# A change to a kernel

A Trainium2 kernel in Tile for eight cores. Each change is traced through the code before it is run; then its result is given, and at the end why.

## The inputs

From the reference program:

~~~python
kernel_name = 'mk_adj_preln_d1_adj_256_d006ec'
_drawn_inputs = setup_float32
def setup_float32(seed: int = 0):
    np.random.seed(seed)
    _w = jnp.asarray
    def _rec_inputs():
        import jax
        import jax.numpy as jnp
        _gk = jax.random.key(0)
        x = -0.000929 + 1 * jax.random.normal(jax.random.fold_in(_gk, 1), (8192, 256), jnp.float32)
        _a = jax.random.bernoulli(jax.random.fold_in(_gk, 2), 0.00390625, (8192, 8192))
        _a = jnp.logical_or(_a, jnp.swapaxes(_a, -1, -2))
        _a = jnp.logical_or(_a, jnp.eye(8192, dtype=bool))
        _af = _a.astype(jnp.float32)
        _af = _af * jax.random.uniform(jax.random.fold_in(_gk, 3), (8192, 8192), jnp.float32, 0.05, 1)
        adj = _af
        return x, adj
    x, adj = _rec_inputs()
    def _L0_gnn_setup():
        import jax, jax.numpy as jnp
        import numpy as np
        N = 4096
        IN = 256
        H = 8
        D = 32
        ALPHA = 0.2
        key = jax.random.key(0)
        ks = jax.random.split(key, 9)
        xav = lambda k, sh: jax.random.normal(k, sh, jnp.float32) * np.float32(np.sqrt(2.0 / (sh[0] + sh[-1])))
        return {'x': jax.random.normal(ks[0], (N, IN), jnp.float32), 'adj_matrix': jax.random.uniform(ks[1], (N, N), jnp.float32), 'W': xav(ks[2], (H * D, IN)), 'We': xav(ks[3], (H, 1)), 'be': jnp.zeros((H,), jnp.float32), 'a_src': xav(ks[4], (H, D)), 'a_dst': xav(ks[5], (H, D)), 'Wr': xav(ks[6], (H * D, IN)), 'br': jnp.zeros((H * D,), jnp.float32)}
    _L0_gnn_all = _L0_gnn_setup()
    _L0_gnn_in = {k: v for k, v in _L0_gnn_all.items() if k in ('W', 'We', 'be', 'a_src', 'a_dst', 'Wr', 'br', )}
    del _L0_gnn_all
    return {
        "x": x,
        "adj": adj,
        "L0_gnn_W": _L0_gnn_in["W"],
        "L0_gnn_We": _L0_gnn_in["We"],
        "L0_gnn_be": _L0_gnn_in["be"],
        "L0_gnn_a_src": _L0_gnn_in["a_src"],
        "L0_gnn_a_dst": _L0_gnn_in["a_dst"],
        "L0_gnn_Wr": _L0_gnn_in["Wr"],
        "L0_gnn_br": _L0_gnn_in["br"],
    }
def setup_float32(seed=0):
    import zlib
    import numpy as np
    out = dict(_drawn_inputs(seed))
    spreads = {'L0_gnn_be': (0.0, 0.8), 'L0_gnn_br': (0.0, 0.1)}
    factors = {'L0_gnn_We': 4.996, 'L0_gnn_a_src': 3.188}
    for name, (base, spread) in spreads.items():
        noise = np.random.default_rng([zlib.crc32(name.encode()), seed]).standard_normal(out[name].shape)
        drawn = base * np.exp(spread * noise) if base else spread * noise
        out[name] = jnp.asarray(drawn.astype(out[name].dtype))
    for name, factor in factors.items():
        out[name] = (out[name] * factor).astype(out[name].dtype)
    return out
def setup_inputs():
    return {k: jnp.asarray(v).astype(jnp.bfloat16) for k, v in setup_float32(0).items()}
~~~

## The kernel

This version passes the check below.

~~~python
import numpy as np
import ml_dtypes
import concourse.bass as bass
from concourse import mybir
from concourse.kernels.custom_comms.mesh import tile_mesh_allgather_device
BF = mybir.dt.bfloat16
F32 = mybir.dt.float32
U16 = mybir.dt.uint16
U32 = mybir.dt.uint32
I32 = mybir.dt.int32
A = mybir.AluOpType
AF = mybir.ActivationFunctionType
AX = mybir.AxisListType
H, D, C, NI, P = 8, 32, 256, 8, 128
NL = 12
GRP_T = [(0, 1), (2, 3), (4, 5), (6,), (7,)]
GRP = [0, 0, 1, 1, 2, 2, 3, 4]
FG = 2
RW = 272
TOFF = 264
KC = 2048
GROUP = [list(range(8))]
def input_shard_spec():
    s = ("core_a", "core_b", "hbm")
    return {"x": (s, None), "adj": (s, None)}
def kernel(tc, ins, outs):
    nc = tc.nc
    x, adj = ins["x"], ins["adj"]
    W, We, be = ins["L0_gnn_W"], ins["L0_gnn_We"], ins["L0_gnn_be"]
    a_src, a_dst = ins["L0_gnn_a_src"], ins["L0_gnn_a_dst"]
    Wr, br = ins["L0_gnn_Wr"], ins["L0_gnn_br"]
    out = outs[0]
    bf = ml_dtypes.bfloat16
    def rows(ap, s, r):
        return ap[s * 512:(s + 1) * 512, :].rearrange("(p r) c -> r p c", r=4)[r]
    with tc.sbuf_pool(name="const", bufs=1) as cp:
        ident = cp.tile([P, P], BF, name="ident")
        nc.sync.dma_start(ident[:], nc.inline_tensor(np.eye(P).astype(bf), name="c_ident")[:, :])
        blk = np.zeros((P, 2, H), np.float32)
        for t in range(2):
            for p in range(P):
                blk[p, t, (t * P + p) // D] = 1
        blkc = cp.tile([P, 2, H], BF, name="blkc")
        nc.scalar.dma_start(blkc[:], nc.inline_tensor(blk.astype(bf), name="c_blk")[:, :, :])
        ones1 = cp.tile([1, P], BF, name="ones1")
        nc.vector.memset(ones1[:], 1.0)
        wew = cp.tile([P, H], BF, name="wew")
        nc.sync.dma_start(wew[:], We[:, :].rearrange("h o -> o h").to_broadcast([P, H]))
        beb = cp.tile([P, H], BF, name="beb")
        nc.sync.dma_start(beb[:], be[:].unsqueeze(0).to_broadcast([P, H]))
        brr = cp.tile([1, C], BF, name="brr")
        nc.sync.dma_start(brr[:], br[:].unsqueeze(0))
        sres = cp.tile([P, NI, H], F32, name="sres")
        resid = cp.tile([P, NI, C], BF, name="resid")
        HT = cp.tile([P, 16, 4, RW], BF, name="HT")
        key = [cp.tile([P, KC], F32, name=f"key{c}") for c in range(8192 // KC)]
        for c, k in enumerate(key):
            nc.gpsimd.iota(k[:].bitcast(I32), [[1, KC]], base=c * KC, channel_multiplier=0)
        lkall = cp.tile([P, NI, 16], F32, name="lkall")
        f8all = cp.tile([P, NI, 8], F32, name="f8all")
        onesc = cp.tile([P, 1], BF, name="onesc")
        nc.vector.memset(onesc[:], 1.0)
        zero = cp.tile([P, H, 33], BF, name="zero")
        nc.vector.memset(zero[:], 0.0)
        wkey = cp.tile([P, P], F32, name="wkey")
        nc.gpsimd.iota(wkey[:].bitcast(I32), [[1, P]], base=0, channel_multiplier=0)
        def const(name, arr, dt):
            t = cp.tile(list(arr.shape), dt, name=name)
            nc.gpsimd.dma_start(t[:], nc.inline_tensor(arr, name="c_" + name)[tuple([slice(None)] * arr.ndim)])
            return t
        pi = np.arange(P)
        jrev = const("jrev", np.eye(P)[::-1].astype(bf), BF)
        selw = np.zeros((P, 8, P), np.float32)
        for e in range(8):
            for l in range(4):
                cc, g = np.arange(l * 32, l * 32 + 32), np.arange(32)
                selw[e * 4 + l, e, cc] = 1
                selw[32 + l * 8 + e, e, cc] = -(31 - 2 * g)
                selw[64 + l * 8 + e, e, cc] = -1
                selw[96, e, cc] = -(g * g // 16 * 16)
                selw[97, e, cc] = -(g * g % 16)
        selw = const("selw", selw.astype(bf), BF)
        gcol = const("gcol", (pi % 32)[:, None].astype(np.float32), F32)
        OHs = cp.tile([P, 4, 4, 8, P], BF, name="OHs")
        rq = [cp.tile([P, 4, H, P], BF, name=f"rq{k}") for k in range(2)]
        segw = const("segw", np.repeat(np.arange(1, 65, dtype=np.float32)[None], P, 0), F32)
        rowb = const("rowb", np.stack([((it // 4) * 512 + pi * 4 + it % 4) * 64.0 - 1 for it in range(NI)], 1).astype(np.float32), F32)
        shl = cp.tile([P, NI, H], BF, name="shl")
        wd = cp.tile([P, H, P], BF, name="wd")
        for h in range(H):
            nc.vector.tensor_tensor(wd[:, h, :], ident[:], wew[:, h:h + 1].to_broadcast([P, P]), A.mult)
        adjw = adj[:, :].rearrange("r (s w) -> (r s) w", w=P)
        with tc.tile_pool(name="dr", bufs=1, space=bass.MemoryType.DRAM) as dr, \
                tc.sbuf_pool(name="wa", bufs=2) as wa:
            NC = 8192 // KC
            T = [{} for _ in range(NI)]
            def hi(ap, n):
                return ap.bitcast(BF).rearrange("p (e t) -> p e t", t=2)[:, :, 1]
            def lo(ap):
                return ap.bitcast(U16).rearrange("p (e t) -> p e t", t=2)[:, :, 0]
            def a_load(it):
                T[it]["at"] = []
                for c in range(NC):
                    at = wa.tile([P, KC], BF, name="at", bufs=4)
                    (nc.scalar if it == 2 else nc.sync).dma_start(at[:], rows(adj, it // 4, it % 4)[:, c * KC:(c + 1) * KC])
                    T[it]["at"].append(at)
            def a_key(it, c):
                nc.gpsimd.tensor_copy(hi(key[c][:], KC), T[it]["at"][c][:])
            def a_max(it, s):
                if s == 0:
                    T[it]["cand"] = wa.tile([P, 64, 8], F32, name="cand", bufs=1)
                c, o = divmod(s * P, KC)
                nc.vector.max(T[it]["cand"][:, s, :], key[c][:, o:o + P])
            def a_win(it):
                t = T[it]
                cand = t["cand"]
                fl = wa.tile([P, 64], F32, name="fl")
                nc.vector.scalar_tensor_tensor(
                    fl[:], cand[:].bitcast(BF).rearrange("p s (e t) -> p s e t", t=2)[:, :, 7, 1], 0.0, segw[:], A.is_gt, A.mult)
                f8 = f8all[:, it, :]
                nc.vector.max(f8, fl[:])
                sg = wa.tile([P, 1], F32, name="sg")
                nc.vector.tensor_scalar(sg[:], f8all[:, it, 0:1], 1.0, None, A.max)
                wix = wa.tile([P, 1], U32, name="wix")
                nc.vector.tensor_tensor(wix[:], sg[:], rowb[:, it:it + 1], A.add)
                so = wa.tile([P, 1], F32, name="so")
                nc.vector.tensor_scalar(so[:], sg[:], 1.0, 128.0, A.subtract, A.mult)
                win = wa.tile([P, P], BF, name="win")
                nc.gpsimd.indirect_dma_start(win[:], None, adjw, bass.IndirectOffsetOnAxis(ap=wix[:], axis=0))
                t["so"], t["win"] = so, win
                t["mk"] = wa.tile([P, P], F32, name="mk")
                t["cand2"] = wa.tile([P, 520], F32, name="cand2", bufs=1)
            def a_merge(it, s):
                t = T[it]
                cs = t["cand"][:, s * 4:(s + 1) * 4, :].rearrange("p a e -> p (a e)")
                m8 = t["mk"][:, s * 8:(s + 1) * 8]
                nc.vector.max(m8, cs)
                nc.vector.match_replace(t["cand2"][:, s * 32:(s + 1) * 32], m8, cs, 0.0)
            def a_left(it):
                t = T[it]
                nc.vector.tensor_copy(hi(wkey[:], P), t["win"][:])
                w8 = wa.tile([P, 8], F32, name="w8")
                nc.vector.max(w8[:], wkey[:])
                wk2 = wa.tile([P, P], F32, name="wk2")
                nc.vector.match_replace(wk2[:], w8[:], wkey[:], 0.0)
                c2 = t["cand2"][:, 512:520]
                nc.vector.max(c2, wk2[:])
                nc.vector.tensor_scalar(lo(c2), lo(c2), t["so"][:, 0:1], None, A.add)
                nc.vector.tensor_copy(f8all[:, it, 2:3], hi(c2, 8)[:, 7:8])
                lk = lkall[:, it, :]
                nc.vector.max(lk[:, 0:8], t["cand2"][:])
                nc.vector.match_replace(t["cand2"][:], lk[:, 0:8], t["cand2"][:], 0.0)
                nc.vector.max(lk[:, 8:16], t["cand2"][:])
                t["lk"] = lk[:, 0:NL]
            with tc.sbuf_pool(name="pro", bufs=1) as pr, \
                    tc.tile_pool(name="prps", bufs=2, space=bass.MemoryType.PSUM) as pp:
                xs = pr.tile([P, NI, C], BF, name="xs")
                for it in range(NI):
                    (nc.sync, nc.scalar)[it % 2].dma_start(
                        xs[:, it, :], rows(x, it // 4, it % 4))
                wsb = pr.tile([P, 2, C], BF, name="wsb")
                nc.sync.dma_start(wsb[:], W[:, :].rearrange("(t p) c -> p t c", p=P))
                wrsb = pr.tile([P, 2, C], BF, name="wrsb")
                nc.scalar.dma_start(wrsb[:], Wr[:, :].rearrange("(t p) c -> p t c", p=P))
                acol = pr.tile([P, 2, 2], BF, name="acol")
                nc.sync.dma_start(acol[:, :, 0:1], a_dst[:, :].rearrange("(t h) d -> (h d) t", t=2).unsqueeze(2))
                nc.scalar.dma_start(acol[:, :, 1:2], a_src[:, :].rearrange("(t h) d -> (h d) t", t=2).unsqueeze(2))
                a_load(0)
                for c in range(NC):
                    if c < 2:
                        nc.scalar.activation(hi(key[c][:], KC), T[0]["at"][c][:], AF.Copy)
                    else:
                        a_key(0, c)
                rw = pr.tile([P, 2, C + 32], BF, name="rw")
                wrT = pr.tile([P, 2, C], BF, name="wrT")
                for src, dst in ((wsb, rw), (wrsb, wrT)):
                    pt = pp.tile([P, 2, C], BF, name="pt", tag="pt")
                    for ch in range(2):
                        for t in range(2):
                            nc.tensor.transpose(pt[:, ch, t * P:(t + 1) * P], src[:, t, ch * P:(ch + 1) * P], ident[:])
                    nc.vector.tensor_copy(dst[:, :, 0:C], pt[:])
                Am = pr.tile([P, 2, 2, H], BF, name="Am")
                for t in range(2):
                    for k in range(2):
                        nc.vector.tensor_tensor(Am[:, t, k, :], blkc[:, t, :],
                                                acol[:, t, k:k + 1].to_broadcast([P, H]), A.mult)
                for ch in range(2):
                    pa = pp.tile([P, 16], F32, name="pa")
                    for t in range(2):
                        nc.tensor.matmul(pa[:], wsb[:, t, ch * P:(ch + 1) * P], Am[:, t], start=t == 0, stop=t == 1)
                    nc.vector.tensor_copy(rw[:, ch, C:C + 16], pa[:])
                    nc.vector.tensor_tensor(rw[:, ch, C + 16:C + 32], pa[:], rw[:, ch, C:C + 16], A.subtract)
                st = pr.tile([P, NI, 6], F32, name="st")
                mv = pr.tile([P, NI, 2], F32, name="mv")
                rs = pr.tile([P, NI], F32, name="rs")
                nb = pr.tile([P, NI], F32, name="nb")
                for g in range(2):
                    for it in range(g * 4, g * 4 + 4):
                        nc.vector.bn_stats(st[:, it, :], xs[:, it, :])
                        nc.vector.bn_aggr(mv[:, it, :], st[:, it, :])
                    gs = slice(g * 4, g * 4 + 4)
                    nc.vector.tensor_scalar(rs[:, gs], mv[:, gs, 1], 1e-5, None, A.add)
                    nc.scalar.activation(rs[:, gs], rs[:, gs], AF.Sqrt)
                    nc.vector.reciprocal(rs[:, gs], rs[:, gs])
                    nc.vector.scalar_tensor_tensor(nb[:, gs], mv[:, gs, 0], -1.0, rs[:, gs], A.mult, A.mult)
                mine = pr.tile([P, NI, RW], BF, name="mine")
                h0T = pr.tile([P, 2, NI, P], BF, name="h0T")
                nc.vector.memset(mine[:, :, 0:264].rearrange("p i (h e) -> p i h e", h=H)[:, :, :, D:D + 1], 1.0)
                for it in range(NI):
                    h0 = pr.tile([P, C], BF, name="h0", bufs=3)
                    nc.scalar.activation(h0[:], xs[:, it, :], AF.Relu, bias=nb[:, it:it + 1], scale=rs[:, it:it + 1])
                    pt = pp.tile([P, 2, P], BF, name="ph", tag="pt")
                    for ch in range(2):
                        nc.tensor.transpose(pt[:, ch, :], h0[:, ch * P:(ch + 1) * P], ident[:])
                    nc.vector.tensor_copy(h0T[:, :, it, :], pt[:])
                    ph = pp.tile([P, C + 32], F32, name="phh")
                    for ch in range(2):
                        nc.tensor.matmul(ph[:], h0T[:, ch, it, :], rw[:, ch, :], start=ch == 0, stop=ch == 1)
                    nc.scalar.activation(mine[:, it, 0:264].rearrange("p (h e) -> p h e", h=H)[:, :, 0:D],
                                         ph[:, 0:C].rearrange("p (h d) -> p h d", h=H), AF.Copy)
                    sv = pr.tile([P, 16], F32, name="sv", bufs=2)
                    nc.vector.tensor_copy(sv[:], ph[:, C + 16:C + 32])
                    nc.vector.tensor_tensor(sv[:], sv[:], ph[:, C:C + 16], A.add)
                    nc.vector.tensor_copy(mine[:, it, TOFF:TOFF + H], sv[:, 0:8])
                    nc.vector.tensor_tensor(sres[:, it, :], sv[:, 8:16], beb[:], A.add)
                    if it % 4 == 3:
                        g = it // 4
                        tile_mesh_allgather_device(
                            tc, HT[:].rearrange("p (R s) r c -> s p R (r c)", R=8)[g],
                            mine[:, g * 4:g * 4 + 4, :].rearrange("p i c -> p (i c)"), "R p f -> S p R f", replica_groups=GROUP)
                        if g == 0:
                            nc.gpsimd.memset(rq[0][96:P].rearrange("p q h n -> p (q h n)").bitcast(I32), 0x3F803F80)
                for it in range(NI):
                    pq = pp.tile([P, C], F32, name="pq", tag="pa")
                    for ch in range(2):
                        nc.tensor.matmul(pq[:], h0T[:, ch, it, :], wrT[:, ch, :], start=ch == 0, stop=False)
                    nc.tensor.matmul(pq[:], ident[:], xs[:, it, :], start=False, stop=False)
                    nc.tensor.matmul(pq[:], ones1[:], brr[:], start=False, stop=True)
                    nc.scalar.activation(resid[:, it, :], pq[:], AF.Copy)
            nc.gpsimd.memset(OHs[:].rearrange("p l q e n -> p (l q e n)").bitcast(F32), 0.0)
            nc.gpsimd.memset(rq[1][96:P].rearrange("p q h n -> p (q h n)").bitcast(I32), 0x3F803F80)
            nc.vector.tensor_copy(shl[:], sres[:])
            tab = dr.tile([8192, RW], BF, name="tab")
            for s in range(64):
                a_max(0, s)
            a_load(1)
            for c in range(NC):
                nc.scalar.activation(hi(key[c][:], KC), T[1]["at"][c][:], AF.Copy)
            for s in (0, 2, 4, 6, 8, 10, 12, 14, 1, 3, 5, 7, 9, 11, 13, 15):
                nc.scalar.dma_start(tab[s * 512:(s + 1) * 512, :].rearrange("(p r) c -> p r c", r=4), HT[:, s])
            psx = tc.tile_pool(name="ps", bufs=1, space=bass.MemoryType.PSUM)
            ps = psx.__enter__()
            wkx = tc.sbuf_pool(name="wk", bufs=2, reuse_waits="tile")
            wk = wkx.__enter__()
            def b_bits(it):
                t = T[it]
                mlo = lo(t["mk"][:])
                t1 = wk.tile([P, P], U16, name="t1")
                t2 = wk.tile([P, P], U16, name="t2")
                t3 = wk.tile([P, P], U16, name="t3")
                tg = wk.tile([P, 2, 4, 4, 8], BF, name="tg")
                nc.vector.tensor_scalar(t1[:], mlo, 5, 12, A.logical_shift_right, A.bitwise_and)
                nc.vector.tensor_scalar(t2[:], mlo, 3, None, A.bitwise_and)
                nc.vector.tensor_scalar(t3[:], mlo, 2, 31, A.logical_shift_right, A.bitwise_and)
                nc.vector.tensor_tensor(t1[:], t1[:], t2[:], A.add)
                nc.vector.tensor_copy(tg[:, 0].rearrange("p q l e -> p q e l"), t1[:].rearrange("p (q e l) -> p q e l", q=4, l=4))
                nc.vector.tensor_copy(tg[:, 1].rearrange("p q l e -> p q e l"), t3[:].rearrange("p (q e l) -> p q e l", q=4, l=4))
                t["tg"] = tg
                t["mb"] = wk.tile([P, P], BF, name="mb")
                nc.vector.tensor_scalar(t["mb"][:], hi(t["mk"][:], P), 0.0, -1e30, A.is_le, A.mult)
            def b_lix(it):
                t = T[it]
                t["lix"] = wk.tile([P, NL], U32, name="lix")
                nc.vector.tensor_copy(t["lix"][:], lo(t["lk"]))
                t["lmb"] = wk.tile([P, NL], F32, name="lmb")
                nc.vector.tensor_scalar(t["lmb"][:], hi(t["lk"], NL), 0.0, -1e30, A.is_le, A.mult)
            def b_tr(it):
                pg = ps.tile([P, 2, P], F32, name="pg", tag=f"po{(it + 1) % 2}", bufs=1)
                for k, m_ in ((0, jrev), (1, ident)):
                    nc.tensor.matmul(pg[:, k, :], T[it]["tg"][:, k].rearrange("p q l e -> p (q l e)"), m_[:],
                                     start=True, stop=True, skip_group_check=True)
                T[it]["pg"] = pg
            def b_pack(it):
                t = T[it]
                pg = t["pg"]
                pk = wk.tile([P, 32], F32, name="pk")
                pku = wk.tile([P, 32], U16, name="pku")
                pv = pg[:, 0, :].rearrange("p (e n) -> p e n", n=4)
                gT = wk.tile([P, 2, P], BF, name="gT")
                nc.vector.tensor_copy(gT[:, 0, :], pg[:, 1, :])
                nc.vector.scalar_tensor_tensor(gT[:, 1, :], gT[:, 0, :], -31.0, gT[:, 0, :], A.add, A.mult)
                nc.vector.tensor_scalar(pk[:], pv[:, :, 3], 16.0, None, A.mult)
                nc.vector.tensor_tensor(pk[:], pk[:], pv[:, :, 2], A.add)
                nc.vector.scalar_tensor_tensor(pk[:], pk[:], 16.0, pv[:, :, 1], A.mult, A.add)
                nc.vector.scalar_tensor_tensor(pku[:], pk[:], 16.0, pv[:, :, 0], A.mult, A.add)
                tgd = dr.tile([P, 32], U16, name="tgd", bufs=2)
                gd = dr.tile([2, P, P], BF, name="gd", bufs=2)
                nc.sync.dma_start(gd[:, :, :].rearrange("k p n -> p k n"), gT[:])
                nc.sync.dma_start(tgd[:, :], pku[:])
                t["tgd"], t["gd"] = tgd, gd
            def b_bcast(it):
                t = T[it]
                tagB = wk.tile([P, 4, 8, 32], U16, name="tagB", bufs=3)
                gB = wk.tile([P, 4, 8, P], BF, name="gB", bufs=1)
                for l in range(4):
                    nc.sync.dma_start(gB[l * 32:(l + 1) * 32], t["gd"][0].rearrange("(q l e) n -> l q (e n)", l=4, e=8)[l].unsqueeze(0).to_broadcast([32, 4, 8 * P]))
                for l in range(4):
                    nc.sync.dma_start(tagB[l * 32:(l + 1) * 32], t["tgd"][:, :].rearrange("(q l e) n -> l q (e n)", l=4, e=8)[l].unsqueeze(0).to_broadcast([32, 4, 256]))
                t["tagB"], t["gB"] = tagB, gB
            def b_rq(it):
                t = T[it]
                rqt = rq[it % 2]
                for k in range(2):
                    for q in range(4):
                        nc.sync.dma_start(rqt[32 + 32 * k:64 + 32 * k, q], t["gd"][k, q * 32:(q + 1) * 32, :].unsqueeze(1).to_broadcast([32, H, P]))
            def b_px(it):
                t = T[it]
                t["y"] = wk.tile([P, 128 + NL, H], F32, name="y", bufs=1)
                t["px"] = [ps.tile([P, 64, H], F32, name=f"px{b}", tag=f"px{b}", bufs=1) for b in range(2)]
            def b_px2(it, b, k):
                t = T[it]
                mhi = hi(t["mk"][:], P)
                px = t["px"][b]
                if k == 0:
                    nc.tensor.matmul(px[:], ident[:], t["mb"][:, b * 64:(b + 1) * 64].unsqueeze(2).to_broadcast([P, 64, H]),
                                     start=True, stop=False)
                elif k <= 1:
                    nc.tensor.matmul(px[:], ident[:], shl[:, it, :].unsqueeze(1).to_broadcast([P, 64, H]),
                                     start=False, stop=False)
                else:
                    for h in range((k - 2) * 4, (k - 1) * 4):
                        nc.tensor.matmul(px[:, :, h], wd[:, h, :], mhi[:, b * 64:(b + 1) * 64], start=False, stop=False)
            def b_oh(it):
                t = T[it]
                gf = t["gB"][:].rearrange("p q e n -> p (q e n)")
                nc.vector.tensor_scalar(gf, gf, gcol[:, 0:1], None, A.is_equal)
                for l in range(4):
                    nc.sync.dma_start(OHs[l * 32:(l + 1) * 32, l], t["gB"][l * 32:(l + 1) * 32])
            def b_t(it, q, k):
                t = T[it]
                for e in range(k, k + 1):
                    sr = q * 8 + e
                    for l in range(4):
                        sl = sr * 4 + l
                        nc.tensor.matmul_sparse(t["px"][sl // 64][:, sl % 64, :], OHs[:, l, q, e, :], t["tagB"][:, q, e, :],
                                                HT[:, sr // 2, :, TOFF:TOFF + H], start=False, stop=sl % 64 == 63)
            def b_left(it):
                t = T[it]
                G = wk.tile([P, NL, RW], BF, name="G", bufs=1)
                for k in range(NL):
                    nc.gpsimd.indirect_dma_start(G[:, k, :], None, tab[:, :], bass.IndirectOffsetOnAxis(ap=t["lix"][:, k:k + 1], axis=0))
                t["G"] = G
            def b_xl(it):
                t = T[it]
                G = t["G"]
                xl = wk.tile([P, NL, H], F32, name="xl")
                lhi = hi(t["lk"], NL)
                nc.gpsimd.tensor_tensor(xl[:], lhi.unsqueeze(2).to_broadcast([P, NL, H]), wew[:].unsqueeze(1).to_broadcast([P, NL, H]), A.mult)
                nc.gpsimd.tensor_tensor(xl[:], xl[:], sres[:, it, :].unsqueeze(1).to_broadcast([P, NL, H]), A.add)
                nc.gpsimd.tensor_tensor(xl[:], xl[:], t["lmb"][:].unsqueeze(2).to_broadcast([P, NL, H]), A.add)
                nc.gpsimd.tensor_tensor(xl[:], xl[:], G[:, :, TOFF:TOFF + H], A.add)
                t["xl"] = xl
            def b_yl(it):
                t = T[it]
                nc.vector.scalar_tensor_tensor(t["y"][:, 128:128 + NL, :], t["xl"][:], 0.2, t["xl"][:], A.mult, A.max)
            def b_relu(it, b):
                t = T[it]
                nc.scalar.activation(t["y"][:, b * 64:(b + 1) * 64, :], t["px"][b][:], AF.Relu, scale=0.8)
            def b_y(it, b):
                t = T[it]
                yy = t["y"][:, b * 64:(b + 1) * 64, :]
                nc.vector.scalar_tensor_tensor(yy, t["px"][b][:], 0.2, yy, A.mult, A.add)
            def b_m(it):
                t = T[it]
                t["m"] = wk.tile([P, H], F32, name="m")
                nc.vector.tensor_reduce(t["m"][:], t["y"][:].rearrange("p s h -> p h s"), AX.X, A.max)
            def b_z(it):
                t = T[it]
                t["z"] = wk.tile([P, 128 + NL, H], BF, name="z", bufs=1)
                nc.vector.tensor_tensor(t["z"][:], t["y"][:], t["m"][:].unsqueeze(1).to_broadcast([P, 128 + NL, H]), A.subtract)
            def b_exp(it):
                t = T[it]
                t["pr"] = t["z"]
                nc.scalar.activation(t["pr"][:], t["z"][:], AF.Exp)
            def b_pT(it):
                t = T[it]
                t["ptp"] = ps.tile([P, H, P], BF, name="ptp", tag=f"po{it % 2}", bufs=1)
                for h in range(H):
                    nc.tensor.transpose(t["ptp"][:, h, :], t["pr"][:, 0:128, h], ident[:])
            def b_pTc(it):
                t = T[it]
                pT = wk.tile([P, H, P], BF, name="pT", bufs=1)
                nc.vector.tensor_copy(pT[:], t["ptp"][:])
                t["pT"] = pT
            def b_pTd(it):
                for q in range(4):
                    nc.sync.dma_start(rq[it % 2][0:32, q], T[it]["pT"][q * 32:(q + 1) * 32])
            def b_gp(it):
                t = T[it]
                t["GP"] = wk.tile([P, NL, H, 33], BF, name="GP", bufs=1)
                nc.gpsimd.tensor_tensor(t["GP"][:], t["G"][:, :, 0:264].rearrange("p k (h e) -> p k h e", h=H),
                                        t["pr"][:, 128:128 + NL, :].unsqueeze(3).to_broadcast([P, NL, H, 33]), A.mult)
            def c_start(it):
                t = T[it]
                t["po"] = ps.tile([P, H, 33], F32, name="po", tag=f"po{it % 2}", bufs=1)
                nc.tensor.matmul(t["po"][:], ident[:], zero[:], start=True, stop=False)
            def c_left(it, k):
                nc.tensor.matmul(T[it]["po"][:], ident[:], T[it]["GP"][:, k], start=False, stop=False)
            def c_sel(it, sr):
                t = T[it]
                q, e = divmod(sr, 8)
                pw = ps.tile([P, 2, 4, P], F32, name="pw", bufs=2)
                for hg in range(2):
                    nc.tensor.matmul(pw[:, hg], selw[:, e, :], rq[it % 2][:, q, hg * 4:hg * 4 + 4, :], start=True, stop=True)
                t["pw", sr] = pw
            def c_act(it, sr):
                t = T[it]
                t["wt", sr] = wk.tile([P, H, P], BF, name="wt", bufs=3)
                nc.scalar.activation(t["wt", sr][:], t["pw", sr][:].rearrange("p a h n -> p (a h) n"), AF.Relu)
            def c_mm(it, sr):
                t = T[it]
                q, e = divmod(sr, 8)
                for h in range(H):
                    nc.tensor.matmul_sparse(t["po"][:, h, :], t["wt", sr][:, h, :], t["tagB"][:, q, e, :],
                                            HT[:, sr // 2, :, h * 33:h * 33 + 33], start=False,
                                            stop=sr == 31 and h == H - 1)
            def d_fin(it):
                t = T[it]
                po = t["po"]
                rec = wk.tile([P, H], F32, name="rec")
                nc.vector.reciprocal(rec[:], po[:, :, D])
                o1 = wk.tile([P, H, D], F32, name="o1", bufs=1)
                nc.vector.tensor_tensor(o1[:], po[:, :, 0:D], rec[:].unsqueeze(2).to_broadcast([P, H, D]), A.mult)
                g = GRP[it]
                if it == GRP_T[g][0]:
                    T[it]["res"] = wk.tile([P, len(GRP_T[g]) * C + (NI if g == FG else 0)], BF, name="res", tag="res", bufs=1 if len(GRP_T[g]) > 1 else 1)
                res = T[GRP_T[g][0]]["res"]
                o = (it - GRP_T[g][0]) * C
                nc.vector.tensor_tensor(res[:, o:o + C], o1[:].rearrange("p h d -> p (h d)"), resid[:, it, :], A.add)
            def d_out(g):
                res = T[GRP_T[g][0]]["res"]
                every = wk.tile([P, 8, res.shape[1]], BF, name="every", tag="every", bufs=1)
                tile_mesh_allgather_device(tc, every[:], res[:], "R p f -> S p R f", replica_groups=GROUP)
                T[GRP_T[g][0]]["every"] = every
            def d_store(g):
                for k, it in enumerate(GRP_T[g]):
                    nc.sync.dma_start(out[:, :].rearrange("(R s p r) c -> s r p R c", R=8, s=2, r=4)[it // 4, it % 4],
                                      T[GRP_T[g][0]]["every"][:, :, k * C:(k + 1) * C])
            flagi = cp.tile([1, NI + 1], I32, name="flagi")
            def f_flag():
                fa = wk.tile([P, NI, 3], F32, name="fa", bufs=1)
                nc.vector.tensor_copy(fa[:, :, 0], lkall[:].bitcast(BF).rearrange("p i (e t) -> p i e t", t=2)[:, :, NL, 1])
                nc.vector.tensor_copy(fa[:, :, 1:3], f8all[:, :, 1:3])
                fm = wk.tile([P, NI], F32, name="fm", bufs=1)
                nc.vector.tensor_reduce(fm[:], fa[:], AX.X, A.max)
                o = len(GRP_T[FG]) * C
                nc.vector.tensor_scalar(T[GRP_T[FG][0]]["res"][:, o:o + NI], fm[:], 0.0, None, A.is_gt)
            def f_sum():
                pf = ps.tile([1, 8, NI], F32, name="pf", tag="px1", bufs=1)
                nc.tensor.matmul(pf[:], onesc[:], T[GRP_T[FG][0]]["every"][:, :, len(GRP_T[FG]) * C:], start=True, stop=True)
                fs = wk.tile([1, NI + 1], F32, name="fs", bufs=1)
                nc.vector.tensor_reduce(fs[:, 0:NI], pf[:].rearrange("p r i -> p i r"), AX.X, A.max)
                nc.vector.tensor_reduce(fs[:, NI:NI + 1], fs[:, 0:NI], AX.X, A.max)
                nc.vector.tensor_copy(flagi[:], fs[:])
            ET = mybir.EngineType
            with tc.manual_schedule(engines={ET.PE, ET.DVE, ET.Activation, ET.SP, ET.Pool}):
                ev = {}
                def at_(u, f, *a):
                    ev.setdefault(int(u), []).append((f, a))
                for m in range(NI):
                    A0, B0, D0 = 64 * (m - 2), 64 * (m - 1), 64 * (m + 1)
                    late = m > 1
                    if late:
                        at_(A0 - (24 if m == 2 else 60), a_load, m)
                        for c in range(NC):
                            at_(A0 + ((-23, -22, -21, -8) if m == 2 else (-41, -34, -31, -8))[c], a_key, m, c)
                    for s in range(64 if m else 0):
                        at_(A0 - 12 + s * 0.5 if late else A0 - 14 + s * 0.57, a_max, m, s)
                    at_(A0 + (20 if late else 23), a_win, m)
                    for s in range(16):
                        at_(A0 + 21 + s * 0.45 if late else A0 + 24 + s * 0.64, a_merge, m, s)
                    at_(A0 + (29 if late else 35), b_bits, m)
                    at_(A0 + (43 if late else 59 if m else 39), a_left, m)
                    at_(A0 + (44 if late else 60 if m else 40), b_lix, m)
                    at_(A0 + (32 if late else 39 if m else 36), b_tr, m)
                    at_(A0 + (33 if late else 41 if m else 37), b_pack, m)
                    at_(B0 - (0 if m else 21), b_left, m)
                    at_(A0 + (39 if late else 46), b_bcast, m)
                    at_(A0 + (50 if late else 58) if m else B0 + 22, b_oh, m)
                    at_(B0 - (23 if late else 20), b_px, m)
                    for b in range(2):
                        for k in range(4):
                            at_(B0 - (22 if late else 19) + (b * 4 + k) * (2.6 if late else 2.2 if m else 0.8), b_px2, m, b, k)
                    at_(B0 + (1 if m else 23), b_rq, m)
                    for q in range(4):
                        for k in range(8):
                            at_(B0 + 2 + (8 * q + k) * 0.9 if m else B0 + 23 + (8 * q + k) * 0.35, b_t, m, q, k)
                    for f, a, u0, u1 in ((b_xl, (), 24, 25), (b_yl, (), 37, 31), (b_relu, (0,), 38, 33), (b_relu, (1,), 39, 34),
                                         (b_y, (0,), 41, 34), (b_y, (1,), 42, 35), (b_m, (), 43, 36), (b_z, (), 44, 37),
                                         (b_exp, (), 51, 44), (b_gp, (), 52, 45), (b_pT, (), 54, 47), (b_pTc, (), 56, 48), (b_pTd, (), 56, 49)):
                        at_(B0 + (u1 if m else u0), f, m, *a)
                    at_(D0 + 3, d_fin, m)
                    if m == GRP_T[GRP[m]][-1]:
                        at_(D0 + 17, d_out, GRP[m])
                        at_(D0 + 31, d_store, GRP[m])
                at_(64 * 6 + 5, f_flag)
                at_(64 * 6 + 60, f_sum)
                for U in range(-160, 64 * (NI + 1) + 2):
                    n, u = divmod(U, 64)
                    k, odd = divmod(U, 2)
                    if not odd and 0 <= k < 32 * NI:
                        if k == 0:
                            c_sel(0, 0)
                        if k % 32 == 0:
                            c_start(k // 32)
                        c_act(*divmod(k, 32))
                    if not odd and 0 <= k <= 32 * NI:
                        if k + 1 < 32 * NI:
                            c_sel(*divmod(k + 1, 32))
                        if k:
                            c_mm(*divmod(k - 1, 32))
                    for f, a in ev.get(U, []):
                        f(*a)
                    if 0 <= n < NI:
                        if 30 <= u < 30 + NL:
                            c_left(n, u - 30)
            wkx.__exit__(None, None, None)
            psx.__exit__(None, None, None)
        flag = nc.values_load(flagi[0:1, NI:NI + 1], min_val=0, max_val=4096)
        with tc.If(flag > 0):
            with tc.sbuf_pool(name="dn", bufs=1) as dp:
                sel = dp.tile([H, H, P], BF, name="sel")
                nc.gpsimd.dma_start(sel[:], nc.inline_tensor(
                    np.repeat(np.eye(H)[:, :, None], P, 2).astype(bf), name="c_sel")[:, :, :])
                with tc.tile_pool(name="dps", bufs=2, space=bass.MemoryType.PSUM) as dq:
                    def dT(s):
                        return rq[s // 8][0:H].rearrange("p q h n -> p (q h n)")[:, (s % 8) * 512:(s % 8 + 1) * 512].rearrange("p (r g) -> p r g", r=4)
                    at = OHs[:, 0:2].rearrange("p l q e n -> p (l q e n)").rearrange("p (s r g) -> p s r g", s=16, r=4)
                    pm = OHs[:, 2:4].rearrange("p l q e n -> p (l q e n)").rearrange("p (s r g) -> p s r g", s=16, r=4)
                    for s in range(16):
                        pt = dq.tile([H, 4, P], BF, name="pt")
                        for r in range(4):
                            nc.tensor.transpose(pt[:, r, :], HT[:, s, r, TOFF:TOFF + H], ident[:])
                        nc.vector.tensor_copy(dT(s), pt[:])
                    for it in range(NI):
                        ft = nc.values_load(flagi[0:1, it:it + 1], min_val=0, max_val=4096)
                        with tc.If(ft > 0):
                            atr = dp.tile([P, 8192], BF, name="atr")
                            nc.sync.dma_start(atr[:], rows(adj, it // 4, it % 4))
                            nc.vector.tensor_copy(at.rearrange("p s r g -> p s g r"),
                                                  atr[:].rearrange("p (s g r) -> p s g r", s=16, r=4))
                            dmb = dp.tile([P, 16, 4, P], BF, name="dmb", tag="atr")
                            nc.vector.tensor_scalar(dmb[:], at, 0.0, -1e30, A.is_le, A.mult)
                            dpo = dq.tile([P, H, D + 1], F32, name="dpo")
                            for h in range(H):
                                dm4 = dp.tile([P, 4], F32, name="dm4", bufs=2)
                                for s in range(16):
                                    dx = dq.tile([P, 4, P], F32, name="dx")
                                    nc.tensor.matmul(dx[:], ident[:], dmb[:, s], start=True, stop=False)
                                    nc.tensor.matmul(dx[:], sel[:, h, :], dT(s), start=False, stop=False)
                                    nc.tensor.matmul(dx[:], wd[:, h, :], at[:, s], start=False, stop=True)
                                    dy = key[s // 4][:, (s % 4) * 512:(s % 4 + 1) * 512].rearrange("p (r g) -> p r g", r=4)
                                    nc.scalar.activation(dy, dx[:], AF.Identity, bias=sres[:, it, h:h + 1])
                                    nc.vector.scalar_tensor_tensor(dy, dy, 0.2, dy, A.mult, A.max)
                                dm = dp.tile([P, 1], F32, name="dm", bufs=2)
                                for c in range(4):
                                    nc.vector.tensor_reduce(dm4[:, c:c + 1], key[c][:], AX.X, A.max)
                                nc.vector.tensor_reduce(dm[:], dm4[:], AX.X, A.max)
                                nc.vector.tensor_scalar(dm[:], dm[:], -1.0, None, A.mult)
                                for c in range(4):
                                    nc.scalar.activation(pm[:, c * 4:(c + 1) * 4].rearrange("p s r g -> p (s r g)"), key[c][:], AF.Exp, bias=dm[:, 0:1])
                                for s in range(16):
                                    ptt = dq.tile([P, 4, P], BF, name="ptt", tag="pt")
                                    for r in range(4):
                                        nc.tensor.transpose(ptt[:, r, :], pm[:, s, r, :], ident[:])
                                    dpT = dp.tile([P, 4, P], BF, name="dpT", bufs=3)
                                    nc.vector.tensor_copy(dpT[:], ptt[:])
                                    for r in range(4):
                                        nc.tensor.matmul(dpo[:, h, :], dpT[:, r, :], HT[:, s, r, h * 33:h * 33 + 33],
                                                         start=(s == 0 and r == 0 and h == 0), stop=(s == 15 and r == 3),
                                                         skip_group_check=True)
                            dres = dp.tile([P, C], BF, name="dres")
                            drec = dp.tile([P, H], F32, name="drec", bufs=2)
                            nc.vector.reciprocal(drec[:], dpo[:, :, D])
                            dt1 = dp.tile([P, H, D], F32, name="dt1", bufs=2)
                            nc.vector.tensor_tensor(dt1[:], dpo[:, :, 0:D], drec[:].unsqueeze(2).to_broadcast([P, H, D]), A.mult)
                            nc.vector.tensor_tensor(dres[:], dt1[:].rearrange("p h d -> p (h d)"), resid[:, it, :], A.add)
                            dev = dp.tile([P, 8, C], BF, name="dev", bufs=2)
                            tile_mesh_allgather_device(tc, dev[:], dres[:], "R p f -> S p R f", replica_groups=GROUP)
                            nc.sync.dma_start(out[:, :].rearrange("(R s p r) c -> s r p R c", R=8, s=2, r=4)[it // 4, it % 4], dev[:])
~~~

## The check

Each version is built for the chip and then run in the instruction-level simulator with its race detector on. The run must end, and the outputs must be finite and agree with the reference within bounds. A version can fail by a data race, a semaphore race, a deadlock, NaN or inf, wrong values, a read of memory that it has not written, or a refusal by the build. The simulator fills memory that was never written with NaN and refuses most reads of bytes that still belong to an earlier tile. Tile gives a tile its slot at its first write; tiles of one tag take their slots in the order in which the code first writes them, while other ready work may be reordered; a deadlock over slots is found when the kernel is built.

## Change 1, to the kernel above

~~~diff
--- before.py
+++ after.py
@@ -363,13 +363,10 @@
             def b_yl(it):
                 t = T[it]
                 nc.vector.scalar_tensor_tensor(t["y"][:, 128:128 + NL, :], t["xl"][:], 0.2, t["xl"][:], A.mult, A.max)
-            def b_relu(it, b):
-                t = T[it]
-                nc.scalar.activation(t["y"][:, b * 64:(b + 1) * 64, :], t["px"][b][:], AF.Relu, scale=0.8)
             def b_y(it, b):
                 t = T[it]
                 yy = t["y"][:, b * 64:(b + 1) * 64, :]
-                nc.vector.scalar_tensor_tensor(yy, t["px"][b][:], 0.2, yy, A.mult, A.add)
+                nc.vector.scalar_tensor_tensor(yy, t["px"][b][:], 0.2, t["px"][b][:], A.mult, A.max)
             def b_m(it):
                 t = T[it]
                 t["m"] = wk.tile([P, H], F32, name="m")
@@ -495,7 +492,7 @@
                     for q in range(4):
                         for k in range(8):
                             at_(B0 + 2 + (8 * q + k) * 0.9 if m else B0 + 23 + (8 * q + k) * 0.35, b_t, m, q, k)
-                    for f, a, u0, u1 in ((b_xl, (), 24, 25), (b_yl, (), 37, 31), (b_relu, (0,), 38, 33), (b_relu, (1,), 39, 34),
+                    for f, a, u0, u1 in ((b_xl, (), 24, 25), (b_yl, (), 37, 31),
                                          (b_y, (0,), 41, 34), (b_y, (1,), 42, 35), (b_m, (), 43, 36), (b_z, (), 44, 37),
                                          (b_exp, (), 51, 44), (b_gp, (), 52, 45), (b_pT, (), 54, 47), (b_pTc, (), 56, 48), (b_pTd, (), 56, 49)):
                         at_(B0 + (u1 if m else u0), f, m, *a)
~~~

### Trace

1. Hunks in diff order.
 - `b_relu` is deleted. It was an Activation write of `t["y"][:, b*64:(b+1)*64, :]` from `t["px"][b]`, with Relu and scale 0.8.
 - `b_y` keeps the output `yy` and in0 `t["px"][b][:]`. Its in1 changes from `yy` (SBUF) to `t["px"][b][:]` (PSUM), and the second op goes from add to max.
 - The schedule tuple loses the two `b_relu` entries at u 38/39 (m=0) and 33/34 (m>0). No tag, shape or constant changes.

2. Arithmetic. The old form gave 0.2x + relu(0.8x): x for x>0 and 0.2x for x<0. The new form on paper is max(0.2x, x), the same leaky function. For a masked slot, x is near -1e30 and both give -2e29. If both operands really carry x, the algebra holds.

3. Who writes `yy` before it is read? `y` is `[P, 140, H]` F32, bufs=1. Slots 128..139 come from `b_yl`, slots 0..63 from `b_y(0)`, slots 64..127 from `b_y(1)`. For m=0 these are at u 37, 41, 42 with `b_m` at 43. For m=1 they are at 31, 34, 35 with `b_m` at 36, and m=7 matches m=1. All 140 slots are written before `b_m` reduces over `t["y"][:]`, and `b_y` no longer reads `yy`, so losing the Relu write leaves no unwritten bytes.

4. Slot of `y`. Its first write used to be whichever of `b_yl` and `b_relu` was issued first; now it is `b_yl`, or `b_y` on the same engine. The preceding tile's last reader is `b_z(m-1)`, traced a whole round of 64 steps earlier. No cycle arises: `tensor_tensor(t["z"][:], t["y"][:], ...)` takes no data from round m and is traced ahead of the first write of `y` in round m.

5. Waits lost with the block. `b_relu` waited on the last PE write of `px[b]`, and `b_y` waited on Activation for `yy`. `b_y` itself still reads `t["px"][b]`, so it gets its own dependency on the PE writes. For b=0 the last is sl=63 (sr=15, l=3), for b=1 sl=127 (sr=31). In round m=1, `b_t(1,3,7)` stands at B0+2+27.9, so u=29, before 34 and 35. The next `px` of either tag is first written at B0-22 of the next round, which is u=42, or later, after `b_y`; Tile's release follows the sole remaining reader. Ordering is complete.

6. Bank use. `px[b]` is `[P, 64, 8]` F32: 64*8*4 = 2048 bytes, exactly one bank. With Activation's read removed, the only engines on it are PE and DVE, ordered by the dependency in step 5. A collision is excluded.

7. Is each new operand legal for its engine? Both tensor inputs of the new instruction, in0 and in1, are `t["px"][b][:]`, allocated by `ps.tile(..., tag=f"px{b}")` from a pool with `space=bass.MemoryType.PSUM`. The Trainium skill, in "PSUM — Partial Sum Buffer", states that a VectorE instruction may take at most one tensor input from PSUM, and that with two the chip reads the second as zeros. Pointer scalars are exempt, but in1 is a tensor stream and 0.2 is the immediate. Naming the same tile twice gives no listed exemption. The operand rule is broken in all 16 `b_y` calls, 8 rounds by 2 banks.

8. Do other lines pair two PSUM inputs? `b_pack` multiplies `pv[:, :, 3]` into SBUF `pk` first, and the prologue copies `ph[:, C+16:C+32]` into `sv` before adding `ph[:, C:C+16]`. `d_fin` takes `po` with SBUF `rec`. `b_y` is the only pair.

9. What if the instruction got through? With in1 as zero the result is max(0.2x, 0). A masked slot yields 0 rather than -2e29 and a live x=2 yields 0.4 rather than 2. Softmax over the slots then gives empty slots real weight, so outputs would be finite and wrong.

10. Weighing. Order, initialisation, slots and banks close. The fault is the two-PSUM operand pair, certain on every schedule. It is visible statically from both access patterns, so an operand check at build meets it first. The skill does not say that this builder makes that check; without it, wrong values follow by step 9. The forecast is a refusal by the build, with wrong values as the alternative.

Verdict before the run: the build refuses it (chance of passing: 10 in 100).

### Result

The version was refused by the build.

~~~text
AssertionError: scalar_tensor_tensor: in0 and in1 cannot both be in PSUM; an instruction reads at most one non-scalar input from PSUM (copy one to SBUF first)
~~~

## Trying a fix

Step 7 found this fault. The message's `in0` and `in1` are the two `t["px"][b][:]` operands of `scalar_tensor_tensor` in `b_y`. The repair must supply one of them from SBUF, and the tile slice `yy` is already there to hold it.

~~~diff
--- before.py
+++ after.py
@@ -367,5 +367,6 @@
                 t = T[it]
                 yy = t["y"][:, b * 64:(b + 1) * 64, :]
-                nc.vector.scalar_tensor_tensor(yy, t["px"][b][:], 0.2, t["px"][b][:], A.mult, A.max)
+                nc.vector.tensor_copy(yy, t["px"][b][:])
+                nc.vector.scalar_tensor_tensor(yy, t["px"][b][:], 0.2, yy, A.mult, A.max)
             def b_m(it):
                 t = T[it]
~~~

The copy writes x into `yy`, so the second instruction reads one tensor from PSUM and one from SBUF and yields max(0.2x, x). No tile, tag or byte is added. There are 16 more VectorE instructions, all between the last sparse matmul on the bank and the next write of its slot. In-place use of `yy` as `in1` was in the passing kernel. A hidden second fault seems unlikely. Chance of passing: 93 in 100.

The patched version passed the check.

The pass confirms that one PSUM and one SBUF tensor input satisfy the rule; the patched version was not run on a chip. The patch cures the fault: `in1` now carries x, so the result is max(0.2x, x). `b_relu` stays deleted and the hand-off from ScalarE stays gone. What is given up is the single instruction: each `b_y` now issues two on VectorE and reads `px` twice. No other place needs mending.

## Why change 1 failed

Apart from pointer scalars and the inputs of the `MATCH_VALUE_LOAD` + `FIND_INDEX_8` and `MATCH_VALUE_LOAD` + `MATCH_REPLACE_8` pairs, a VectorE instruction may take at most one tensor input from PSUM, and naming one tile twice still makes two inputs. The limit is stated in the PSUM page of the Trainium skill, and the builder asserts it. Order and timing play no part. Before the change `b_relu` had already put the Relu of 0.8x into SBUF `y`, so `b_y` took only `px` from PSUM and `yy` from SBUF.

On a chip. The build refuses this version, so no program exists and nothing reaches a chip.

The trace in hindsight. The forecast was right, and step 7 decided it.

Step 4 is false in "a whole round of 64 steps earlier". `b_z` stands at u 44 for m=0 and 37 after, and the next `b_yl` at u 31, so the distance is 51 steps for m=1 and 58 for later rounds. The slot conclusion still holds.

The result settles the doubt of step 10, whether this builder makes the check. Step 9's wrong values were not run.

To carry over. In a VectorE instruction with two tensor inputs, such as one that replaces a two-engine pair, check the memory of each: in0 and in1 may not both be in PSUM, even when they are the same tile. A pointer scalar does not count.
